# Final feed-forward stage: the ternary activation turn moves from the tensor engine to 2-byte DMA transposes issued by sync, with new staging views and schedule offsets

A Trainium2 kernel in raw Bass, reviewed for correctness before it was run.

## The reference

~~~python
import numpy as np
import jax
import jax.numpy as jnp
def _softmax(x, axis=-1):
    return jax.nn.softmax(x, axis=axis)
def _gelu(x):
    return jax.nn.gelu(x, approximate=True)
def _silu(x):
    return jax.nn.silu(x)
def _sigmoid(x):
    return jax.nn.sigmoid(x)
def _layernorm(x, axis=-1, eps=1e-05):
    m = jnp.mean(x, axis=axis, keepdims=True)
    v = jnp.var(x, axis=axis, keepdims=True)
    return (x - m) / jnp.sqrt(v + eps)
def _scatter_add(tgt, idx, src, axis=0):
    return tgt.at[idx].add(src)
def _segment_sum(src, seg, n):
    return jax.ops.segment_sum(src, seg, n)
kernel_name = 'mk_seq_postln_d1_jaxref_r4_49c945'
def setup_inputs(seed: int=0):
    np.random.seed(seed)
    _w = jnp.asarray
    def _L0_attn_setup():
        import jax, jax.numpy as jnp
        import numpy as np
        DIM_MODEL = 512
        DQK = 64
        DV = 64
        NUM_HEADS = 32
        NUM_GROUPS = 8
        H_PER_G = NUM_HEADS // NUM_GROUPS
        ROPE_THETA = 10000.0
        RMS_EPS = 1e-06
        def _rope(x):
            d = x.shape[-1]
            s = x.shape[-2]
            inv_freq = 1.0 / ROPE_THETA ** (jnp.arange(0, d, 2, dtype=jnp.float32) / d)
            ang = jnp.arange(s, dtype=jnp.float32)[:, None] * inv_freq[None, :]
            cos, sin = (jnp.cos(ang), jnp.sin(ang))
            x1, x2 = (x[..., :d // 2], x[..., d // 2:])
            return jnp.concatenate([x1 * cos - x2 * sin, x2 * cos + x1 * sin], axis=-1)
        key = jax.random.key(seed)
        k1, k2, k3 = jax.random.split(key, 3)
        b, s = (2, 512)
        concat = NUM_HEADS * DQK + NUM_GROUPS * (DQK + DV)
        x = jax.random.normal(k1, (b, s, DIM_MODEL), dtype=jnp.float32)
        w_in = jax.random.normal(k2, (concat, DIM_MODEL), dtype=jnp.float32) * DIM_MODEL ** (-0.5)
        w_out = jax.random.normal(k3, (DIM_MODEL, NUM_HEADS * DV), dtype=jnp.float32) * (NUM_HEADS * DV) ** (-0.5)
        rms_w = jnp.ones((DIM_MODEL,), dtype=jnp.float32)
        return {'x': x, 'w_in': w_in, 'w_out': w_out, 'rms_w': rms_w}
    _L0_attn_in = _L0_attn_setup()
    def _L0_ffn_setup():
        import jax, jax.numpy as jnp
        import numpy as np
        def ternary_quantize(t, threshold, scale):
            return jnp.where(t > threshold, scale, jnp.where(t < -threshold, -scale, 0.0)).astype(t.dtype)
        key = jax.random.key(seed)
        k1, k2, k3 = jax.random.split(key, 3)
        B, S, D = (4, 1024, 512)
        x = jax.random.normal(k1, (B, S, D), dtype=jnp.float32)
        weight = jax.random.normal(k2, (D, D), dtype=jnp.float32) * 0.02
        rram_variation = jax.random.normal(k3, (D, D), dtype=jnp.float32) * 0.05
        return {'x': x, 'weight': weight, 'rram_variation': rram_variation}
    _L0_ffn_in = _L0_ffn_setup()
    _d = {'L0_attn_x': _L0_attn_in['x'], 'L0_attn_w_in': _L0_attn_in['w_in'], 'L0_attn_w_out': _L0_attn_in['w_out'], 'L0_attn_rms_w': _L0_attn_in['rms_w'], 'L0_ffn_weight': _L0_ffn_in['weight'], 'L0_ffn_rram_variation': _L0_ffn_in['rram_variation']}
    _x0 = _d['L0_attn_x']
    _d['L0_attn_x'] = jax.random.normal(jax.random.fold_in(jax.random.key(seed), 1), (2, 1024, 512), dtype=_x0.dtype)
    del _x0
    return _d
def reference(L0_attn_x, L0_attn_w_in, L0_attn_w_out, L0_attn_rms_w, L0_ffn_weight, L0_ffn_rram_variation):
    def _L0_attn_ref(x, w_in, w_out, rms_w):
        import jax, jax.numpy as jnp
        import numpy as np
        DIM_MODEL = 512
        DQK = 64
        DV = 64
        NUM_HEADS = 32
        NUM_GROUPS = 8
        H_PER_G = NUM_HEADS // NUM_GROUPS
        ROPE_THETA = 10000.0
        RMS_EPS = 1e-06
        def _rope(x):
            d = x.shape[-1]
            s = x.shape[-2]
            inv_freq = 1.0 / ROPE_THETA ** (jnp.arange(0, d, 2, dtype=jnp.float32) / d)
            ang = jnp.arange(s, dtype=jnp.float32)[:, None] * inv_freq[None, :]
            cos, sin = (jnp.cos(ang), jnp.sin(ang))
            x1, x2 = (x[..., :d // 2], x[..., d // 2:])
            return jnp.concatenate([x1 * cos - x2 * sin, x2 * cos + x1 * sin], axis=-1)
        b, s, _ = x.shape
        y = x * jax.lax.rsqrt(jnp.mean(x * x, axis=-1, keepdims=True) + RMS_EPS) * rms_w
        y = jnp.einsum('bsm,cm->bsc', y, w_in)
        cq = NUM_HEADS * DQK
        ck = NUM_GROUPS * DQK
        q, k, v = (y[..., :cq], y[..., cq:cq + ck], y[..., cq + ck:])
        q = q.reshape(b, s, NUM_GROUPS, H_PER_G, DQK).transpose(0, 2, 3, 1, 4)
        k = k.reshape(b, s, NUM_GROUPS, DQK).transpose(0, 2, 1, 3)[:, :, None]
        v = v.reshape(b, s, NUM_GROUPS, DV).transpose(0, 2, 1, 3)[:, :, None]
        q = _rope(q)
        k = _rope(k)
        qk = jnp.einsum('bghsd,bgxpd->bghsp', q, k) * DQK ** (-0.5)
        causal = jnp.tril(jnp.ones((s, s), dtype=bool))
        qk = jnp.where(causal, qk, -jnp.inf)
        attn = jax.nn.softmax(qk, axis=-1)
        o = jnp.einsum('bghsp,bgxpd->bghsd', attn, v)
        o = o.transpose(0, 3, 1, 2, 4).reshape(b, s, NUM_HEADS * DV)
        y = jnp.einsum('bsc,mc->bsm', o, w_out)
        return x + y
    def _L0_ffn_ref(x, weight, rram_variation):
        import jax, jax.numpy as jnp
        import numpy as np
        def ternary_quantize(t, threshold, scale):
            return jnp.where(t > threshold, scale, jnp.where(t < -threshold, -scale, 0.0)).astype(t.dtype)
        TH_X, SC_X = (0.33, 0.5)
        TH_W, SC_W = (0.2, 0.6)
        x_q = ternary_quantize(x, TH_X, SC_X)
        w_q = ternary_quantize(weight, TH_W, SC_W)
        w_rram = w_q + rram_variation
        return jnp.einsum('bsd,od->bso', x_q, w_rram)
    x = L0_attn_x
    x = _layernorm(x + _L0_attn_ref(x, L0_attn_w_in, L0_attn_w_out, L0_attn_rms_w), axis=-1)
    x = _layernorm(x + _L0_ffn_ref(x, L0_ffn_weight, L0_ffn_rram_variation), axis=-1)
    return x
_drawn_inputs = setup_inputs
def setup_inputs(seed=0):
    import zlib
    import numpy as np
    out = dict(_drawn_inputs(seed))
    spreads = {'L0_attn_rms_w': (1.0, 0.2)}
    factors = {}
    for name, (base, spread) in spreads.items():
        noise = np.random.default_rng([zlib.crc32(name.encode()), seed]).standard_normal(out[name].shape)
        drawn = base * np.exp(spread * noise) if base else spread * noise
        out[name] = jnp.asarray(drawn.astype(out[name].dtype))
    for name, factor in factors.items():
        out[name] = (out[name] * factor).astype(out[name].dtype)
    return out
~~~

## The kernel before

This version passed the check below.

Parts that the change does not touch are left out, as marked.

~~~python
from contextlib import ExitStack
import concourse.bass as bass
from concourse import mybir
F32 = mybir.dt.float32
F32R = mybir.dt.float32r
BF16 = mybir.dt.bfloat16
ALU = mybir.AluOpType
ACT = mybir.ActivationFunctionType
AX_X = mybir.AxisListType.X
P = 128
DH = 64
NG = 8
HG = 4
BANK = 512
MASKED = -1e30
ROPE_THETA = 10000.0
RMS_EPS = 1e-6
LN_EPS = 1e-5
TH_X, SC_X = 0.33, 0.5
TH_W, SC_W = 0.2, 0.6
NT = 8
HALF = NT // 2
CHUNKS = 12
UNITS = NT * (NT + 1) // 2
BODY = 2 * UNITS
KEYS = NT * P
P_SLOTS = 15
P_BASE = (0, 1, 3, 7, 0, 9, 0, 7)
PLACE = (1, 2, 0)
SCORED = (0, 4, 8, 12, 16, 24, 32, 40, 48)
P_AFTER = ((-1, 6), (-1, 6), (-1, 6), (-1, 7), (0, 2), (0, 3), (0, 4), (0, 5))
X_KINDS = ("pj", "vt", "op", "norm", "tern", "ffn")
RING = 2
STEPS = 8
FIRST_TILES = 8
POOL_TILES = 14
def first_unit(s):
    return s * (s + 1) // 2
def score_steps(s):
    if s < HALF:
        return [(h, 0) for h in range(HG)]
    return [(h, c) for pair in (0, 2) for c in range(2) for h in (pair, pair + 1)]
def k_slots(b, half):
    return 0 if half else HALF + HALF * (b % 2)
def swaps(n):
    return sum(32 if m % 3 == 0 else 64 for m in range(n, -1, -2))
class Plan:
    def __init__(self, slots, units):
        self.units = units
        self.ahead = [[] for _ in range(slots)]
        self.behind = [[] for _ in range(slots)]
    def number(self):
# ... lines 53 to 58 left out
FIRST = (
# ... lines 60 to 68 left out
OPENING = dict(
    SCORES=(
# ... lines 71 to 85 left out
    PROJECT=(
# ... lines 87 to 92 left out
    SQUARES=(0, 3),
    NORMS=(
        (20, 24), (26, 34), (36, 41), (42, 44), (49, 57), (65, 97), (107, 136), (151, 167)
    ),
    W_OUT=(10, 20),
    LOAD=213,
    W_IN=(296, 296, 300, 300),
    OUTPUT=(
# ... lines 101 to 104 left out
MIDDLE = dict(
    SCORES=(
# ... lines 107 to 121 left out
    PROJECT=(
# ... lines 123 to 127 left out
    W_OUT=(51, 51),
    LOAD=177,
    W_IN=(255, 260, 287, 294),
    OUTPUT=(
# ... lines 132 to 135 left out
FINAL = dict(
    SCORES=(
# ... lines 138 to 151 left out
    PROJECT=(
# ... lines 153 to 155 left out
    W_OUT=(29, 30),
    FFN_IN=(
        (254, 314), (322, 334), (344, 366), (374, 388)
    ),
    OUTPUT=(
        (17, 20, 21, 28), (23, 24, 25, 52), (22, 22, 32, 60), (38, 50, 58, 68), (39, 42, 58, 75), (22, 33, 62, 87),
        (22, 31, 38, 77), (14, 32, 50, 83), (13, 29, 32, 46), (26, 28, 54, 71), (37, 52, 69, 81), (51, 54, 67, 91),
        (53, 56, 64, 109), (28, 31, 85, 107), (51, 54, 65, 88), (20, 24, 33, 62), (22, 22, 37, 68)
    ),
    LAYER=(
        (347, 392, 408, 416, 416, 418, 470), (380, 394, 415, 429, 442, 444, 474), (386, 425, 438, 444, 448, 456, 482),
        (403, 435, 448, 454, 483, 484, 520), (410, 438, 470, 495, 511, 515, 543), (416, 452, 496, 517, 522, 524, 557),
        (451, 481, 500, 521, 524, 529, 559), (472, 496, 515, 528, 537, 543, 603), (493, 511, 535, 566, 571, 572, 607),
        (531, 554, 569, 572, 581, 588, 623), (538, 564, 575, 582, 588, 605, 632), (559, 570, 589, 591, 603, 617, 642),
        (560, 586, 614, 620, 625, 631, 642), (569, 604, 621, 630, 645, 654, 669), (615, 622, 640, 650, 652, 686, 687),
        (637, 653, 655, 661, 664, 687, 687)
    ))
def body_plan(opening, last):
    plan = Plan(BODY + (15 if last else 0), BODY)
    at_pass = OPENING if opening else FINAL if last else MIDDLE
    placed = []
    def put(at, e):
        placed.append((at, len(placed), e))
    for b, s in [(0, s) for s in range(2, NT)] + [(1, s) for s in range(NT)] + (
            [] if last else [(2, 0), (2, 1)]):
        scores, exps, norm, spread = at_pass["SCORES"][b * NT + s - 2]
        for at, (h, c) in zip(scores, score_steps(s)):
            put(at, ("sc", b, s, h, c))
        for h in range(HG):
            put(exps[h], ("ex", b, s, h))
        put(norm, ("rc", b, s))
        put(spread, ("rs", b, s))
    for n, (chunks, turn) in enumerate(at_pass["PROJECT"], 0 if opening else 1):
        b, half = divmod(n + 1, 2)
        for c, places in zip((2, 0, 1), chunks):
            for kind, at in zip(("pj", "sw", "ro", "hl"), places):
                put(at, (kind, b, half, c))
        put(turn, ("vt", b, half))
    if opening:
        for n, at in enumerate(at_pass["SQUARES"]):
            put(at, ("sq", FIRST_TILES // 4 + n))
        for n, (scaled, turned) in enumerate(at_pass["NORMS"]):
            put(scaled, ("xn", FIRST_TILES + n))
            put(turned, ("norm", FIRST_TILES + n))
    for c, at in enumerate(at_pass["W_OUT"]):
        put(at, ("wo", c))
    if not last:
        put(at_pass["LOAD"], ("lw",))
        for c, at in enumerate(at_pass["W_IN"]):
            put(at, ("w", c))
    else:
        for n, (loaded, turned) in enumerate(at_pass["FFN_IN"]):
            put(loaded, ("fl", n))
            put(turned, ("fw", n))
        for t in range(2 * NT):
            for kind, at in zip(("ln", "x1", "tn", "tern", "ffn", "res", "out"), at_pass["LAYER"][t]):
                put(at, (kind, t))
    for b, s in [(-1, NT - 1)] + [(b, s) for b in range(2) for s in range(NT)]:
        end = b * UNITS + first_unit(s + 1) - 1
        if (b, s) == (-1, NT - 1) and opening or (b, s) == (1, NT - 1) and not last:
            continue
        for kind, lag in zip(("oe", "on", "oh", "op"), at_pass["OUTPUT"][b * NT + s + 1]):
            put(STEPS * end + lag, (kind, b, s))
    for at, _, e in sorted(placed):
        slot, step = divmod(at, STEPS)
        (plan.ahead if step < STEPS // 2 else plan.behind)[slot].append(e)
    return plan.number()
def first_plan():
    plan = Plan(1, 0)
    plan.ahead[0] = list(FIRST)
    return plan.number()
def seq_block(nc, x, w_in, w_out, rms_w, ffn_w, ffn_r, cos, sin, ident_d, tri_d, row_d, out):
    B, S, D = x.shape
    TT = B * S // P
    KC = D // P
    QC = HG * DH
    WC = QC + 2 * DH
    NQ = NG * QC
    assert B == 2 and S == NT * P and D == BANK and WC <= BANK
    LAST = NG - 1
# ... lines 236 to 243 left out
    with ExitStack() as ctx:
        def sb(name, shape, dt=F32):
            return ctx.enter_context(nc.sbuf_tensor(name, shape, dt))
        def ps(name):
            return ctx.enter_context(nc.psum_tensor(name, [P, BANK], F32))
        def sem(name):
            return ctx.enter_context(nc.semaphore(name))
# ... lines 251 to 292 left out
        s_ps = ctx.enter_context(nc.psum_tensor("s", [P, 2 * BANK], F32))
# ... lines 294 to 341 left out
        prob_lo_done = sem("prob_lo_done")
        pv_done = sem("pv_done")
        o_low_done = sem("o_low_done")
        o_raw_done = sem("o_raw_done")
        o_t_done = sem("o_t_done")
        o_hi_done = sem("o_hi_done")
        o_lo_done = sem("o_lo_done")
        acc_done = sem("acc_done")
        stat_done = [sem(f"stat_done{n}") for n in (1, 2)]
        var_done = [sem(f"var_done{n}") for n in (1, 2)]
        inv_step = [sem(f"inv_step{n}") for n in (1, 2)]
        inv_done = [sem(f"inv_done{n}") for n in (1, 2)]
        x1_done = sem("x1_done")
        below_done = sem("below_done")
        tern_done = sem("tern_done")
        xq_done = sem("xq_done")
        x2_done = sem("x2_done")
        out_done = sem("out_done")
        stored = sem("stored")
        block = ctx.enter_context(nc.Block())
        met_counts = {}
        def wait(eng, s, g, per_pass, count):
            count += g * per_pass
            if count > met_counts.get((eng, s), 0):
                met_counts[eng, s] = count
                eng.wait_ge(s, count)
        def x_bank(plan, e):
            return x_ps[(plan.base + plan.x[e]) % RING]
        def wait_x_full(eng, plan, g, e):
            wait(eng, x_full, 0, 0, plan.base + plan.x[e] + 1)
            return x_bank(plan, e)
        def wait_x_free(eng, plan, g, e):
            n, past, back = plan.x[e] - RING, plan, 0
            if n < 0:
                if plan is first:
                    return
                past, back = plan.past, 2
            kind, *what = list(past.x)[n]
            if kind == "pj":
                b, half, c = what
                wait(eng, flat_done, g, CHUNKS, chunk(b - back, half, c) + 1)
            elif kind == "vt":
                wait(eng, v_done, g, 4, 2 * (what[0] - back) + what[1] + 1)
            elif kind == "op":
                wait(eng, acc_done, g, 2 * NT, (what[0] - back) * NT + what[1] + 1)
            elif kind == "norm":
                eng.wait_ge(y_lo_done, what[0] + 1)
            elif kind == "tern":
                eng.wait_ge(xq_done, what[0] + 1)
            elif kind == "ffn":
                eng.wait_ge(x2_done, what[0] + 1)
        def chunk(b, half, c):
            return 3 * (2 * b + half) + PLACE[c]
        def scored(b, s, h=0, c=0):
            return b * SCORED[NT] + SCORED[s] + score_steps(s).index((h, c))
        STEPS_MADE = 2 * SCORED[NT]
        def unit_of(u):
            b, u = divmod(u, UNITS)
            s = max(s for s in range(NT) if first_unit(s) <= u)
            return b, s, u - first_unit(s)
        def over_bodies(eng, one):
            for g, plan in enumerate(plans, -1):
                one(g, plan)
        def scratch(n):
            return prob[:, n * BANK:(n + 1) * BANK]
        def tern_tile(t):
            return raw[:, t % 3, :]
        def xn_tile(t):
            return scratch(9 + t % 3) if t < FIRST_TILES else raw[:, 2, :]
        def prob_row(s, h):
            start, cols = P_BASE[s] * BANK, (s + 1) * P
            return prob[:, start + h * cols:start + (h + 1) * cols]
        def below(eng, t):
            if t < 3:
                eng.wait_ge(ffn_lo_done, KC)
            else:
                eng.wait_ge(xq_done, t - 2)
            eng.tensor_scalar(tern_tile(t), acc[:, t, :], -TH_X, None, ALU.is_lt).then_inc(below_done, 1)
        def xq_tile(t):
            return yt_hi[:, :, D + (t % 2) * P:D + (t % 2 + 1) * P]
        def q_half(half):
            return slice(half * BANK, (half + 1) * BANK)
        def k_half(b, half):
            return slice(k_slots(b, half) * P, (k_slots(b, half) + HALF) * P)
        @block.sync
        def _(sp):
            def load_x(n):
                sp.dma_start(acc[:, 4 * n:4 * n + 4, :], x_v[:, 4 * n:4 * n + 4, :]).then_inc(x_in[n], 16)
            def load_win(g):
                sp.dma_start(win_raw[:, :, :], w_in[g]).then_inc(win_in, 16)
            def load_wout(g):
                sp.dma_start(wout_raw[:, :, :], w_out[g]).then_inc(wout_in, 16)
            for t in range(4):
                sp.dma_start(acc[:, t, :], x_v[:, t, :]).then_inc(x_tile_in[t], 16)
            sp.dma_start(ident[:, :], ident_d).then_inc(ident_in, 16)
            load_win(0)
            sp.dma_start(rms[:, :], rms_w).then_inc(rms_in, 16)
            sp.dma_start(scratch(13)[:, 0:P], tri_d).then_inc(consts_in, 16)
            for half in range(2):
                load_x(2 * half + 1)
                sp.dma_start(cos_sb[:, q_half(half)], cos[:, q_half(half)]).then_inc(table_in[half], 16)
                sp.dma_start(sin_sb[:, q_half(half)], sin[:, q_half(half)]).then_inc(table_in[half], 16)
                if half == 0:
                    load_x(2)
            def store(t):
                sp.wait_ge(out_done, t + 1)
                sp.dma_start(out_v[:, t, :], acc[:, t, :]).then_inc(stored, 16)
            def one(g, plan):
                for u in range(len(plan.ahead)):
                    for e in plan.ahead[u] + plan.behind[u]:
                        if e[0] == "rc":
                            _, b, s = e
                            kk = b * NT + s
                            n = kk % 2
                            wait(sp, rows_done, g, 2 * NT, kk + 1)
                            wait(sp, spread_in[n], g, 16 * NT, 16 * (kk // 2))
                            for i in range(4):
                                sp.dma_start(row_d[n, :, i * 32:(i + 1) * 32], turned[i * 32:i * 32 + HG, n, :]
                                             ).then_inc(row_in[n], 16)
                        elif e[0] == "rs":
                            _, b, s = e
                            kk = b * NT + s
                            n = kk % 2
                            wait(sp, row_in[n], g, 64 * NT, 64 * (kk // 2 + 1))
                            wait(sp, o_t_done, g, 2 * NT, kk - 1)
                            rows = row_d[n].rearrange("(a c) q -> a (c q)", a=2).unsqueeze(1).to_broadcast([2, DH, 2 * P])
                            sp.dma_start(spread[:, n, :, :].rearrange("p c q -> p (c q)"), rows
                                         ).then_inc(spread_in[n], 16)
                        elif e[0] == "sw":
                            n = chunk(*e[1:])
                            wait(sp, flat_done, g, CHUNKS, n + 1)
                            for i in range(4 if e[3] < 2 else 2):
                                sp.dma_start(swapped[i * 32:(i + 1) * 32, n % 2, :],
                                             flat[(i ^ 1) * 32:((i ^ 1) + 1) * 32, n % 2, :]
                                             ).then_inc(swapped_in[n % 2], 16)
                        elif e == ("lw",) and plan is not final:
                            wait(sp, wout_done, g, 2, 2)
                            if plan is opening:
                                sp.wait_ge(y_lo_done, TT)
                            load_win(g + 1)
                        elif e == ("w", 3):
                            wait(sp, win_done, g, 4, 8)
                            load_wout(g + 1)
                        elif e[0] == "out":
                            store(e[1])
                        elif e[0] == "fl":
                            n = e[1]
                            sp.wait_ge(wout_done, 2 * NG)
                            if n:
                                sp.wait_ge(ffn_w_done, n)
                            sp.dma_start(raw[:, 0, :], ffn_w[n * P:(n + 1) * P, :]).then_inc(ffn_in[0], 16)
                            sp.dma_start(raw[:, 1, :], ffn_r[n * P:(n + 1) * P, :]).then_inc(ffn_in[1], 16)
            over_bodies(sp, one)
            sp.wait_ge(stored, 16 * TT)
        @block.gpsimd
        def _(pool):
            pool.memset(recip[:, :, :], 0.0).then_inc(consts_set, 1)
            pool.memset(neg_half[:, :], -0.5).then_inc(consts_set, 1)
            pool.memset(mask[:, 0:KEYS - P], 0.0).then_inc(consts_set, 1)
            def inverse_std(n, t):
                inv = inv_std[:, n, t % 4:t % 4 + 1]
# ... lines 503 to 512 left out
            def pool_idle(g, e):
                kind, *what = e
                if kind == "ro":
                    wait(pool, roped, g, CHUNKS, chunk(*what) + 1)
                elif kind == "on":
                    wait(pool, o_t_done, g, 2 * NT, what[0] * NT + what[1] + 1)
                elif kind == "oh":
                    wait(pool, o_lo_done, g, 2 * NT, what[0] * NT + what[1] + 1)
                elif kind == "sq":
                    pool.wait_ge(rstd_done, what[0] + 1)
                elif kind == "fl":
                    pool.wait_ge(ffn_w_done, what[0] + 1)
                elif kind == "x1":
                    pool.wait_ge(below_done, min(what[0] + 1, POOL_TILES))
                elif kind in ("ln", "res"):
                    n = ("ln", "res").index(kind)
                    pool.wait_ge(inv_done[n], (what[0] + 1) * 2)
            def one(g, plan):
                before = None
                for u in range(len(plan.ahead)):
                    for e in plan.ahead[u] + plan.behind[u]:
# ... lines 534 to 536 left out
                        if e[0] == "fl":
# ... lines 538 to 549 left out
                            pool.wait_ge(tern_step, 3 * n + 3)
                            pool.tensor_tensor(raw[:, 2, :], raw[:, 2, :], raw[:, 1, :], ALU.add).then_inc(ffn_w_done, 1)
                        elif e[0] == "x1":
                            t = e[1]
# ... lines 554 to 603 left out
                            kk = b * NT + s
                            wait(pool, o_raw_done, g, 2 * NT, kk + 1)
                            wait(pool, spread_in[kk % 2], g, 16 * NT, 16 * (kk // 2 + 1))
                            pool.tensor_tensor(o_raw[:, :, :], o_raw[:, :, :], spread[:, kk % 2, :, :], ALU.mult
                                               ).then_inc(o_t_done, 1)
                        elif e[0] == "oh":
                            _, b, s = e
                            kk = b * NT + s
                            wait(pool, o_hi_done, g, 2 * NT, kk + 1)
                            pool.tensor_tensor(o_lo[:, :, :], o_raw[:, :, :], o_hi[:, :, :].bitcast(F32), ALU.subtract
                                               ).then_inc(o_lo_done, 1)
                        before = e
            over_bodies(pool, one)
        @block.scalar
        def _(act):
            def move_ternary(t, bank):
                if t >= 2:
                    act.wait_ge(x2_done, t - 1)
                act.activation(xq_tile(t), bank[:, :].rearrange("p (k q) -> p k q", k=KC), ACT.Copy
                               ).then_inc(xq_done, 1)
            def normalise(n, t):
                act.wait_ge(inv_done[n], t * 2 + 2)
                act.activation(acc[:, t, :], acc[:, t, :], ACT.Identity, bias=shift[:, n, t % 4:t % 4 + 1],
                               scale=inv_std[:, n, t % 4:t % 4 + 1]).then_inc((x1_done, out_done)[n], 1)
            def one(g, plan):
                for u in range(len(plan.ahead)):
                    if u < plan.units:
                        wait(act, t_done, g, BODY, u + 1)
                        wait(act, pv_done, g, BODY, u - 1)
                        act.activation(prob_hi[:, u % 2, :], t_ps[u % 2][:, :], ACT.Copy).then_inc(prob_hi_done, 1)
                    for e in plan.ahead[u] + plan.behind[u]:
                        if e[0] == "tern":
                            move_ternary(e[1], wait_x_full(act, plan, g, e))
                        elif e[0] == "x1":
                            normalise(0, e[1])
                        elif e[0] == "out":
                            normalise(1, e[1])
                        elif e[0] == "sq":
                            if e[1]:
                                act.wait_ge(x_in[e[1]], 16)
                            for t in range(4 * e[1], 4 * e[1] + 4):
                                if t < 4:
                                    act.wait_ge(x_tile_in[t], 16)
                                if t:
                                    act.wait_ge(ss_done, t)
                                act.activation(scratch(12), acc[:, t, :], ACT.Square, accum_out=ss[:, t:t + 1]
                                               ).then_inc(ss_done, 1)
                        elif e[0] == "norm":
                            t = e[1]
                            bank = wait_x_full(act, plan, g, e)
                            act.activation(yt_hi[:, :, t * P:(t + 1) * P],
                                           bank[:, :].rearrange("p (k q) -> p k q", k=KC), ACT.Copy
# ... lines 656 to 670 left out
                        elif e[0] == "wo":
                            wait(act, wout_in, g, 16, 16)
                            if plan is not opening:
                                wait_x_full(act, plan, g, ("op", -1, NT - 1))
                            act.activation(wout_hi[:, e[1], :], wout_raw[:, e[1], :], ACT.Copy).then_inc(wout_hi_done, 1)
                        elif e[0] == "fw":
                            act.wait_ge(ffn_w_done, e[1] + 1)
                            act.activation(ffn_hi[:, e[1], :], raw[:, 2, :], ACT.Copy).then_inc(ffn_hi_done, 1)
                        elif e[0] == "pj":
                            _, b, half, c = e
                            n = chunk(b, half, c)
                            bank = wait_x_full(act, plan, g, e)
                            wait(act, parts_done, g, CHUNKS, n - 1)
                            if n % 3 == 2:
                                wait(act, v_hi_done, g, 4, 2 * b + half + 1)
                            act.activation(flat[:, n % 2, :], bank[:, :], ACT.Copy).then_inc(flat_done, 1)
                        elif e[0] == "hl":
                            _, b, half, c = e
# ... lines 689 to 691 left out
                            if c < 2:
                                wait(act, sc_full, g, STEPS_MADE, (b - 1) * SCORED[NT] + SCORED[HALF * (half + 1)])
                                act.activation(q_t[0:DH, 2 * c, at], x[0:DH, :], ACT.Copy)
                                act.activation(q_t[DH:P, 2 * c + 1, at], x[DH:P, :], ACT.Copy).then_inc(parts_hi, 1)
                            else:
                                wait(act, sc_full, g, STEPS_MADE, (b if half else b - 1) * SCORED[NT])
                                for rows in (slice(0, DH), slice(DH, P)):
                                    mm = act.activation(k_t[rows, 0, k_half(b, half)], x[0:DH, :], ACT.Copy)
                                mm.then_inc(parts_hi, 1)
                        elif e[0] == "oe":
                            _, b, s = e
                            k = b * NT + s
                            wait(act, pv_done, g, BODY, b * UNITS + first_unit(s + 1))
                            wait(act, o_raw_done, g, 2 * NT, k)
                            act.activation(o_low[:, :], ot_ps[k % 2][DH:P, :], ACT.Copy).then_inc(o_low_done, 1)
                        elif e[0] == "oh":
                            _, b, s = e
                            kk = b * NT + s
                            wait(act, o_t_done, g, 2 * NT, kk + 1)
                            wait(act, acc_done, g, 2 * NT, kk)
                            act.activation(o_hi[:, :, :], o_raw[:, :, :], ACT.Copy).then_inc(o_hi_done, 1)
            over_bodies(act, one)
        @block.vector
        def _(dve):
# ... lines 716 to 722 left out
            def ternary(t):
# ... lines 724 to 727 left out
                dve.scalar_tensor_tensor(out=tern_tile(t), in0=acc[:, t, :], scalar=TH_X, in1=tern_tile(t),
                                         op0=ALU.is_gt, op1=ALU.subtract).then_inc(tern_done, 1)
            def residual(t, bank):
                dve.scalar_tensor_tensor(out=acc[:, t, :], in0=bank[:, :], scalar=SC_X, in1=acc[:, t, :],
                                         op0=ALU.mult, op1=ALU.add).then_inc(x2_done, 1)
            def one(g, plan):
                def events(some):
                    for e in some:
# ... lines 736 to 741 left out
                        elif e[0] == "res":
                            residual(e[1], wait_x_full(dve, plan, g, ("ffn", e[1])))
                            dve.wait_ge(x2_done, e[1] + 1)
                            statistics(1, e[1])
# ... lines 746 to 797 left out
                        elif e[0] == "sc":
# ... lines 799 to 802 left out
                            back, last = P_AFTER[s]
                            wait(dve, t_done, g, BODY, (b + back) * UNITS + first_unit(last + 1))
                            wait(dve, sc_full, g, STEPS_MADE, n + 1)
                            least = neg_max[:, kk % 4, h:h + 1] if c == s // HALF else low_max[:, h:h + 1]
# ... lines 807 to 838 left out
                        elif e[0] == "vt":
                            _, b, half = e
                            hh, some = 2 * b + half, slice(HALF * half, HALF * (half + 1))
                            v = wait_x_full(dve, plan, g, e)[:, :].rearrange("p (t d) -> p t d", t=HALF)[:, :, DH:P]
                            wait(dve, pv_done, g, BODY, (b - 1) * UNITS)
                            dve.tensor_copy(v_sb[:, b % 2, some, 0:DH], v).then_inc(v_hi_done, 1)
                            wait(dve, v_hi_done, g, 4, hh + 1)
# ... lines 846 to 856 left out
                        elif e[0] == "op":
                            _, b, s = e
                            bank = wait_x_full(dve, plan, g, e)
                            tile = acc[:, (b * NT + s) % TT, :]
                            wait(dve, acc_done, g, 2 * NT, (b - 1) * NT + s)
                            if plan is opening:
                                dve.scalar_tensor_tensor(out=tile, in0=tile, scalar=2.0, in1=bank[:, :], op0=ALU.mult,
                                                         op1=ALU.add).then_inc(acc_done, 1)
                            else:
                                dve.tensor_tensor(tile, tile, bank[:, :], ALU.add).then_inc(acc_done, 1)
                for u in range(len(plan.ahead)):
                    events(plan.ahead[u])
                    if u < plan.units:
                        wait(dve, prob_hi_done, g, BODY, u + 1)
                        wait(dve, pv_done, g, BODY, u - 1)
                        dve.tensor_tensor(prob_lo[:, u % 2, :], t_ps[u % 2][:, :], prob_hi[:, u % 2, :].bitcast(F32),
                                          ALU.subtract).then_inc(prob_lo_done, 1)
                    events(plan.behind[u])
            over_bodies(dve, one)
        @block.tensor
        def _(pe):
            pe.wait_ge(ident_in, 16)
            def turn_ternary(t, bank):
                pe.wait_ge(tern_done, t + 1)
                for c in range(KC):
                    mm = pe.transpose(bank[:, c * P:(c + 1) * P], tern_tile(t)[:, c * P:(c + 1) * P], ident[:, :])
                return mm
            def feed_forward(t, bank):
                pe.wait_ge(xq_done, t + 1)
                for c in range(KC):
                    for w in (ffn_hi, ffn_lo):
                        mm = pe.matmul(bank[:, :], xq_tile(t)[:, c, :], w[:, c, :], start=(c == 0 and w is ffn_hi),
                                       stop=(c == KC - 1 and w is ffn_lo))
                return mm
            def one(g, plan):
                def values(u):
                    b, s, j = unit_of(u)
                    k = b * NT + s
                    wait(pe, prob_hi_done, g, BODY, u + 1)
                    if j == 0:
                        wait(pe, o_raw_done, g, 2 * NT, k - 1)
                    values_t = v_sb[:, b % 2, j, :]
                    pe.matmul(ot_ps[k % 2][:, :], values_t, prob_hi[:, u % 2, :], start=(j == 0), stop=False)
                    wait(pe, prob_lo_done, g, BODY, u + 1)
                    pe.matmul(ot_ps[k % 2][:, :], values_t, prob_lo[:, u % 2, :], start=False, stop=(j == s)
                              ).then_inc(pv_done, 1)
                def events(some):
                    for e in some:
                        if e[0] in X_KINDS:
                            wait_x_free(pe, plan, g, e)
                            bank = x_bank(plan, e)
                        if e[0] == "tern":
                            turn_ternary(e[1], bank).then_inc(x_full, 1)
                        elif e[0] == "ffn":
                            if e[1] == 0:
                                pe.wait_ge(ffn_lo_done, KC)
                            feed_forward(e[1], bank).then_inc(x_full, 1)
                        elif e[0] == "norm":
                            t = e[1]
                            pe.wait_ge(xn_done, t + 1)
                            for k in range(KC):
                                mm = pe.transpose(bank[:, k * P:(k + 1) * P], xn_tile(t)[:, k * P:(k + 1) * P],
                                                  ident[:, :])
                            mm.then_inc(x_full, 1)
                        elif e[0] == "sc":
                            _, b, s, h, c = e
                            n = scored(b, s, h, c)
                            cols, off = min(BANK, (s + 1) * P - c * BANK), n % 2 * BANK
                            keys = k_slots(b, c) * P
                            wait(pe, parts_done, g, CHUNKS, chunk(b, s // HALF, h // 2) + 1)
                            wait(pe, max_done, g, STEPS_MADE, n - 1)
                            for part in range(2):
                                mm = pe.matmul(s_ps[:, off:off + cols], q_t[:, h, s * P:(s + 1) * P],
                                               k_t[:, part, keys:keys + cols], start=(part == 0), stop=(part == 1))
                            mm.then_inc(sc_full, 1)
                        elif e[0] == "pj":
                            _, b, half, c = e
                            wait(pe, win_done, g, 4, 8 if b == 2 else 4)
                            start = (b % 2) * NT + half * HALF
                            if plan is first or plan is opening and b < 2:
                                pe.wait_ge(y_lo_done, start + HALF)
                            at, some = slice(start * P, (start + HALF) * P), slice(c * P, (c + 1) * P)
                            for k in range(KC):
                                for n, (w, y) in enumerate(((win_hi, yt_hi), (win_hi, yt_lo), (win_lo, yt_hi))):
                                    mm = pe.matmul(bank[:, :], w[:, k, some], y[:, k, at],
                                                   start=(k == 0 and n == 0), stop=(k == KC - 1 and n == 2))
                            mm.then_inc(x_full, 1)
                        elif e[0] == "vt":
                            _, b, half = e
                            n = chunk(b, half, 2)
                            wait(pe, roped, g, CHUNKS, n + 1)
                            for i in range(HALF):
                                mm = pe.transpose(bank[:, i * P:(i + 1) * P], flat[:, n % 2, i * P:(i + 1) * P],
                                                  ident[:, :])
                            mm.then_inc(x_full, 1)
                        elif e[0] == "op":
                            _, b, s = e
                            wait(pe, wout_done, g, 2, 2 if b >= 0 else 0)
                            wait(pe, o_hi_done, g, 2 * NT, b * NT + s + 1)
                            wait(pe, o_lo_done, g, 2 * NT, b * NT + s + 1)
                            for c in range(2):
                                for n, (o, w) in enumerate(((o_hi, wout_hi), (o_hi, wout_lo), (o_lo, wout_hi))):
                                    mm = pe.matmul(bank[:, :], o[:, c, :], w[:, c, :], start=(c == 0 and n == 0),
                                                   stop=(c == 1 and n == 2))
                            mm.then_inc(x_full, 1)
                if plan is opening:
                    pe.wait_ge(consts_set, 3)
                for u in range(len(plan.ahead)):
                    if u < plan.units:
                        b, s, j = unit_of(u)
                        if j == 0:
                            wait(pe, ex_done, g, 2 * NT * HG, (b * NT + s + 1) * HG)
                            wait(pe, v_done, g, 4, 2 * b + s // HALF + 1)
                        wait(pe, prob_lo_done, g, BODY, u - 1)
                        for h in range(HG):
                            mm = pe.transpose(t_ps[u % 2][:, h * P:(h + 1) * P],
                                              prob_row(s, h)[:, j * P:(j + 1) * P], ident[:, :])
                        mm.then_inc(t_done, 1)
                    events(plan.ahead[u])
                    events(plan.behind[u])
# ... lines 977 to 979 left out
_INS = ["L0_attn_x", "L0_attn_w_in", "L0_attn_w_out", "L0_attn_rms_w", "L0_ffn_weight", "L0_ffn_rram_variation"]
def shape_constants(seq):
# ... lines 982 to 988 left out
    return {
        "cos_dram": np.ascontiguousarray(np.tile(cos.T, (4, 1))),
        "sin_dram": np.ascontiguousarray(np.tile(np.concatenate([-sin.T, sin.T], 0), (2, 1))),
# ... lines 992 to 1003 left out
def kernel(**inputs):
# ... lines 1005 to 1015 left out
    args = [nc.dram_tensor(n, a.shape, mybir.dt.from_np(a.dtype), kind="ExternalInput").ap() for n, a in arrays.items()]
    args.append(nc.dram_tensor("recip_rows", [2, HG, P], F32).ap())
    args.append(nc.dram_tensor("out", shape, F32, kind="ExternalOutput").ap())
# ... lines 1019 to 1021 left out
~~~

## The change

The change takes the four per-tile transposes of the ternary activations off the tensor engine and out of the two-bank PSUM ring. The values -1, 0 and 1 are exact in bf16, so each `raw` slot now holds the ternary tile in its first half and the turned tile in its second half. One DMA transpose on the sync queue moves one to the other. ScalarE then widens the turned tile into `xq_tile`, and the plan delays `ffn`, `res` and `out` to cover the DMA latency.

~~~diff
--- before.py
+++ after.py
@@ -28,13 +28,14 @@
 P_BASE = (0, 1, 3, 7, 0, 9, 0, 7)
 PLACE = (1, 2, 0)
 SCORED = (0, 4, 8, 12, 16, 24, 32, 40, 48)
 P_AFTER = ((-1, 6), (-1, 6), (-1, 6), (-1, 7), (0, 2), (0, 3), (0, 4), (0, 5))
-X_KINDS = ("pj", "vt", "op", "norm", "tern", "ffn")
+X_KINDS = ("pj", "vt", "op", "norm", "ffn")
 RING = 2
 STEPS = 8
 FIRST_TILES = 8
 POOL_TILES = 14
+TURN_STEPS = 10
 def first_unit(s):
     return s * (s + 1) // 2
 def score_steps(s):
     if s < HALF:
@@ -170,9 +171,9 @@
         (560, 586, 614, 620, 625, 631, 642), (569, 604, 621, 630, 645, 654, 669), (615, 622, 640, 650, 652, 686, 687),
         (637, 653, 655, 661, 664, 687, 687)
     ))
 def body_plan(opening, last):
-    plan = Plan(BODY + (15 if last else 0), BODY)
+    plan = Plan(BODY + (20 if last else 0), BODY)
     at_pass = OPENING if opening else FINAL if last else MIDDLE
     placed = []
     def put(at, e):
         placed.append((at, len(placed), e))
@@ -207,9 +208,13 @@
         for n, (loaded, turned) in enumerate(at_pass["FFN_IN"]):
             put(loaded, ("fl", n))
             put(turned, ("fw", n))
         for t in range(2 * NT):
-            for kind, at in zip(("ln", "x1", "tn", "tern", "ffn", "res", "out"), at_pass["LAYER"][t]):
+            ln, x1, tn, tern, ffn, res, stored = at_pass["LAYER"][t]
+            ffn = max(ffn, tern + TURN_STEPS)
+            res = max(res, ffn + 6)
+            for kind, at in zip(("ln", "x1", "tn", "tern", "ffn", "res", "out"),
+                                (ln, x1, tn, tern, ffn, res, max(stored, res + 20))):
                 put(at, (kind, t))
     for b, s in [(-1, NT - 1)] + [(b, s) for b in range(2) for s in range(NT)]:
         end = b * UNITS + first_unit(s + 1) - 1
         if (b, s) == (-1, NT - 1) and opening or (b, s) == (1, NT - 1) and not last:
@@ -353,8 +358,9 @@
         inv_done = [sem(f"inv_done{n}") for n in (1, 2)]
         x1_done = sem("x1_done")
         below_done = sem("below_done")
         tern_done = sem("tern_done")
+        tern_turned = sem("tern_turned")
         xq_done = sem("xq_done")
         x2_done = sem("x2_done")
         out_done = sem("out_done")
         stored = sem("stored")
@@ -385,10 +391,8 @@
             elif kind == "op":
                 wait(eng, acc_done, g, 2 * NT, (what[0] - back) * NT + what[1] + 1)
             elif kind == "norm":
                 eng.wait_ge(y_lo_done, what[0] + 1)
-            elif kind == "tern":
-                eng.wait_ge(xq_done, what[0] + 1)
             elif kind == "ffn":
                 eng.wait_ge(x2_done, what[0] + 1)
         def chunk(b, half, c):
             return 3 * (2 * b + half) + PLACE[c]
@@ -404,9 +408,11 @@
                 one(g, plan)
         def scratch(n):
             return prob[:, n * BANK:(n + 1) * BANK]
         def tern_tile(t):
-            return raw[:, t % 3, :]
+            return raw[:, t % 3, 0:D // 2].bitcast(BF16)
+        def turned_tile(t):
+            return raw[:, t % 3, D // 2:D].bitcast(BF16).rearrange("p (k q) -> p k q", k=KC)
         def xn_tile(t):
             return scratch(9 + t % 3) if t < FIRST_TILES else raw[:, 2, :]
         def prob_row(s, h):
             start, cols = P_BASE[s] * BANK, (s + 1) * P
@@ -483,8 +489,12 @@
                             wait(sp, win_done, g, 4, 8)
                             load_wout(g + 1)
                         elif e[0] == "out":
                             store(e[1])
+                        elif e[0] == "tern":
+                            t = e[1]
+                            sp.wait_ge(tern_done, t + 1)
+                            sp.dma_start_transpose(turned_tile(t), tern_tile(t)).then_inc(tern_turned, 16)
                         elif e[0] == "fl":
                             n = e[1]
                             sp.wait_ge(wout_done, 2 * NG)
                             if n:
@@ -615,13 +625,13 @@
                         before = e
             over_bodies(pool, one)
         @block.scalar
         def _(act):
-            def move_ternary(t, bank):
+            def move_ternary(t):
                 if t >= 2:
                     act.wait_ge(x2_done, t - 1)
-                act.activation(xq_tile(t), bank[:, :].rearrange("p (k q) -> p k q", k=KC), ACT.Copy
-                               ).then_inc(xq_done, 1)
+                act.wait_ge(tern_turned, 16 * (t + 1))
+                act.activation(xq_tile(t), turned_tile(t), ACT.Copy).then_inc(xq_done, 1)
             def normalise(n, t):
                 act.wait_ge(inv_done[n], t * 2 + 2)
                 act.activation(acc[:, t, :], acc[:, t, :], ACT.Identity, bias=shift[:, n, t % 4:t % 4 + 1],
                                scale=inv_std[:, n, t % 4:t % 4 + 1]).then_inc((x1_done, out_done)[n], 1)
@@ -631,10 +641,10 @@
                         wait(act, t_done, g, BODY, u + 1)
                         wait(act, pv_done, g, BODY, u - 1)
                         act.activation(prob_hi[:, u % 2, :], t_ps[u % 2][:, :], ACT.Copy).then_inc(prob_hi_done, 1)
                     for e in plan.ahead[u] + plan.behind[u]:
-                        if e[0] == "tern":
-                            move_ternary(e[1], wait_x_full(act, plan, g, e))
+                        if e[0] == "ffn":
+                            move_ternary(e[1])
                         elif e[0] == "x1":
                             normalise(0, e[1])
                         elif e[0] == "out":
                             normalise(1, e[1])
@@ -875,13 +885,8 @@
             over_bodies(dve, one)
         @block.tensor
         def _(pe):
             pe.wait_ge(ident_in, 16)
-            def turn_ternary(t, bank):
-                pe.wait_ge(tern_done, t + 1)
-                for c in range(KC):
-                    mm = pe.transpose(bank[:, c * P:(c + 1) * P], tern_tile(t)[:, c * P:(c + 1) * P], ident[:, :])
-                return mm
             def feed_forward(t, bank):
                 pe.wait_ge(xq_done, t + 1)
                 for c in range(KC):
                     for w in (ffn_hi, ffn_lo):
@@ -904,11 +909,9 @@
                     for e in some:
                         if e[0] in X_KINDS:
                             wait_x_free(pe, plan, g, e)
                             bank = x_bank(plan, e)
-                        if e[0] == "tern":
-                            turn_ternary(e[1], bank).then_inc(x_full, 1)
-                        elif e[0] == "ffn":
+                        if e[0] == "ffn":
                             if e[1] == 0:
                                 pe.wait_ge(ffn_lo_done, KC)
                             feed_forward(e[1], bank).then_inc(x_full, 1)
                         elif e[0] == "norm":
~~~

## The check

The check is the build for the chip, then a run in the instruction-level simulator with its race detector on. The run must end, and the outputs must be finite and agree with the reference within bounds. The ways it can end:

A. it passes
B. a data race: two accesses to the same memory (SBUF, PSUM or DRAM) that nothing orders, a PSUM bank conflict among them
C. a semaphore race: a wait that different increments can meet, or an increment or clear that is not ordered with a wait and can change what the wait sees
D. deadlock or hang: instructions wait on each other for ever, whether the build finds the cycle, the simulator stops, or the run times out
E. NaN or inf turns up in an output or on the way
F. wrong values: finite, but they differ from the reference by more than the check allows
G. a read of memory that was never written or still holds another tile's data, or an access out of bounds
H. the build refuses the kernel: no space, an operand or instruction that the hardware rules do not allow, or a check of the builder such as low-precision accumulation
I. the chip stops the program with an error

## The review, before the run

**Semaphore `tern_turned` (highest risk).** Sync issues `sp.dma_start_transpose(turned_tile(t), tern_tile(t)).then_inc(tern_turned, 16)` for all 16 tiles. ScalarE waits at intermediate values with `act.wait_ge(tern_turned, 16 * (t + 1))`. This is sound only if transpose t+1 cannot start before transpose t has landed.

Sync's only guard is `sp.wait_ge(tern_done, t + 1)`. `tern_done` comes from DVE, which runs ahead:
- `tn` events for tiles 0 and 1 stand at 408 and 415, while `res` of tile 0 is now at 432. So `ternary(1)` depends on nothing that follows transpose 0.
- The only feedback is in `below`: `eng.wait_ge(xq_done, t - 2)`, apart from what the order of events on DVE or sync adds for some tiles. By that wait, tile t+1 needs only tile t-2 to have been moved.
- Up to three transposes can be outstanding on this semaphore. Tiles 5, 6 and 7 are issued at 517, 521 and 528, and ScalarE waits for tile 5 only at 527.

The wait for 96 on tile 5 can thus be met partly by increments from tile 6. The Trainium skill's DMA page says that a DMA's 16 increments come from engines finishing independently, that completion is not FIFO per issuing engine, and that each in-flight slot needs its own semaphore. Sharing a queue does not close this.

The older code avoids the pattern:
- `spread_in[n]`, `row_in[n]` and `swapped_in[n % 2]` are split by parity.
- `x_tile_in[t]` is one per load, and `ffn_in` is split in two.
- `stored` is shared but read only at its final total.

`tern_turned` is the exception and deserves the least trust. Three semaphores indexed by `t % 3` would fit the existing feedback.

**Buffer `raw`.** The halves are disjoint: fp32 columns 0:256 and 256:512, each 512 bf16. If the completion wait were sound, reuse would be ordered: transpose t, `xq_done`, `below(t + 3)`, `tern_done`, transpose t+3. Tiles 0 to 2 wait `ffn_lo_done >= KC`, so the weight staging is finished. With the ambiguous wait, ScalarE may read `turned_tile(t)` early, so a data race report is the second possibility.

**PSUM ring.** `tern` leaves `X_KINDS`, `wait_x_free` and `wait_x_full` together. The tight stretch is ffn5 527, ffn6 531, op(1,5) 536, ffn7 538. The op needs res5 at 533 and ffn7 needs res6 at 537; both come earlier in DVE order. Safe.

**Deadlock.** Tiles are now moved at `ffn` time, so Pool's `below` can block past its own step:
- x1(7) at 496 waits for ffn4 at 511, with on(1,5) at 502 queued behind it. ScalarE's oh(1,5) is at 513, after ffn4.
- x1(8) at 511 waits for ffn5 at 527 and delays Pool's oh(1,5). DVE may stall at oe(1,6), 524. ScalarE's oe(1,6) needs `o_raw_done >= 14`, set by oe(1,5), and `pv_done` for units that come before it, so it still reaches ffn5.
- Tiles 4, 5, 6 and 11 have no Pool event in the gap.

No cycle was found. `xq_tile` reuse is still held by `x2_done >= t - 1`, for example res5 at 533 before ffn7 at 538.

**Plan length.** The latest event is 707 and 92 slots give 736 steps. Safe.

**Numerics and layout.** The ternary values are exact in bf16. The old bank held `tern[q, k*128+d]` at `[d, k, q]`. The new view gives the same result if a three-dimensional destination means 128-row blocks with k outermost. That reading, and whether the builder accepts the shape and the `bitcast`, is not shown. The stated hardware limits are met: 2-byte dtype, 128 partitions, SBUF destination, sync queue.

**Transpose streams.** All transposes are issued from sync, so no second transposing stream appears in the code shown.

Chances: A 16%, B 9%, C 54%, D 4%, E 1%, F 5%, G 1%, H 9%, I 1%.

Forecast: C

## The result

The version failed with a semaphore race.

~~~text
SemaphoreRace: Activation (I-7951) waits for semaphore $175 tern_turned >= 16, which can be met by SP (I-1648) (incremented it to 16) and also by SP (I-1656) (incremented it to 32): on hardware the wait may pass after either.
~~~

## The repair

A later version passed the same check. Against the failing version:

~~~diff
--- before.py
+++ after.py
@@ -353,19 +353,19 @@
         o_lo_done = sem("o_lo_done")
         acc_done = sem("acc_done")
         stat_done = [sem(f"stat_done{n}") for n in (1, 2)]
         var_done = [sem(f"var_done{n}") for n in (1, 2)]
         inv_step = [sem(f"inv_step{n}") for n in (1, 2)]
         inv_done = [sem(f"inv_done{n}") for n in (1, 2)]
         x1_done = sem("x1_done")
         below_done = sem("below_done")
         tern_done = sem("tern_done")
-        tern_turned = sem("tern_turned")
+        tern_turned = [sem(f"tern_turned{n}") for n in range(3)]
         xq_done = sem("xq_done")
         x2_done = sem("x2_done")
         out_done = sem("out_done")
         stored = sem("stored")
         block = ctx.enter_context(nc.Block())
         met_counts = {}
         def wait(eng, s, g, per_pass, count):
             count += g * per_pass
             if count > met_counts.get((eng, s), 0):
@@ -487,19 +487,19 @@
                             load_win(g + 1)
                         elif e == ("w", 3):
                             wait(sp, win_done, g, 4, 8)
                             load_wout(g + 1)
                         elif e[0] == "out":
                             store(e[1])
                         elif e[0] == "tern":
                             t = e[1]
                             sp.wait_ge(tern_done, t + 1)
-                            sp.dma_start_transpose(turned_tile(t), tern_tile(t)).then_inc(tern_turned, 16)
+                            sp.dma_start_transpose(turned_tile(t), tern_tile(t)).then_inc(tern_turned[t % 3], 16)
                         elif e[0] == "fl":
                             n = e[1]
                             sp.wait_ge(wout_done, 2 * NG)
                             if n:
                                 sp.wait_ge(ffn_w_done, n)
                             sp.dma_start(raw[:, 0, :], ffn_w[n * P:(n + 1) * P, :]).then_inc(ffn_in[0], 16)
                             sp.dma_start(raw[:, 1, :], ffn_r[n * P:(n + 1) * P, :]).then_inc(ffn_in[1], 16)
             over_bodies(sp, one)
             sp.wait_ge(stored, 16 * TT)
@@ -623,19 +623,19 @@
                             pool.tensor_tensor(o_lo[:, :, :], o_raw[:, :, :], o_hi[:, :, :].bitcast(F32), ALU.subtract
                                                ).then_inc(o_lo_done, 1)
                         before = e
             over_bodies(pool, one)
         @block.scalar
         def _(act):
             def move_ternary(t):
                 if t >= 2:
                     act.wait_ge(x2_done, t - 1)
-                act.wait_ge(tern_turned, 16 * (t + 1))
+                act.wait_ge(tern_turned[t % 3], 16 * (t // 3 + 1))
                 act.activation(xq_tile(t), turned_tile(t), ACT.Copy).then_inc(xq_done, 1)
             def normalise(n, t):
                 act.wait_ge(inv_done[n], t * 2 + 2)
                 act.activation(acc[:, t, :], acc[:, t, :], ACT.Identity, bias=shift[:, n, t % 4:t % 4 + 1],
                                scale=inv_std[:, n, t % 4:t % 4 + 1]).then_inc((x1_done, out_done)[n], 1)
             def one(g, plan):
                 for u in range(len(plan.ahead)):
                     if u < plan.units:
                         wait(act, t_done, g, BODY, u + 1)
~~~

## Why

The fault is one semaphore that counts several transposes in flight, read at intermediate values.

Sync issues `sp.dma_start_transpose(turned_tile(t), tern_tile(t)).then_inc(tern_turned, 16)` once per tile. ScalarE reads the running total with `act.wait_ge(tern_turned, 16 * (t + 1))`.

The message can be tied to tiles by counting. The threshold is 16 only for t = 0, so the wait is tile 0's. Sync issues the transposes in tile order (tiles 0 and 1 stand at plan steps 416 and 429). The increments to 16 and to 32 are therefore tiles 0 and 1.

Nothing holds transpose 1 back until ScalarE has passed its wait for tile 0:

- The one wait in sync's `tern` branch is `sp.wait_ge(tern_done, t + 1)`, so for transpose 1 that branch asks for the second ternary tile from DVE and nothing else.
- In DVE's order that tile (`tn` at 415) comes before the residual of tile 0, now at 432. DVE has not yet waited for anything that depends on tile 0 having been moved.
- `below` makes tiles 0 to 2 wait only for `ffn_lo_done`. From tile 3 on it waits for `xq_done` at t - 2, which leaves up to three tiles between transpose and move.

Both transposes can thus be outstanding when ScalarE waits for 16. Each raises the same semaphore by 16 in parts that land separately, and a total of 16 does not say whose parts arrived. The later thresholds are intermediate values too, except the last, 256, which is the final total; the tool named the first. Not every one is exposed: sync's store of tile 4 (step 543) stands before transpose 8 and waits for an `out_done` that ScalarE raises after moving tile 7 (step 538).

The repair changes three lines. `tern_turned` becomes a list of three. The transpose increments `tern_turned[t % 3]`. ScalarE waits for `tern_turned[t % 3]` at `16 * (t // 3 + 1)`.

The counts agree. Class 0 holds tiles 0, 3, 6, 9, 12 and 15, six transposes or 96, and tile 15 waits for 16 * 6 = 96. Classes 1 and 2 hold five tiles each, 80, and their last waits are for 80.

This cures the fault and does not merely silence the check. The next user of a semaphore is tile t + 3, whose `below` waits for `xq_done` at t + 1. The increment that reaches t + 1 belongs to the move of tile t, which ScalarE issues after its `tern_turned` wait. So transpose t + 3 cannot start until the wait for tile t has passed, and each semaphore has at most one transpose in flight. Two links, where `below` is called and that `ternary` waits for `below_done`, lie in lines left out; the passing run agrees with them. The modulus 3 matches the three `raw` slots and this feedback distance. Two semaphores would need tile t + 2 to be held back by the move of tile t; `below` does not do that, though the order of events on DVE or sync does it for some tiles (not run).

The repair leaves alone the two bf16 views in `raw`, `TURN_STEPS` and the other plan offsets, the removal of `tern` from `X_KINDS` and the widening copy into `xq_tile`. The later version passed with them, so they were not the cause.

The evidence does not settle whether the failing version would have given wrong values, or whether a data race on `turned_tile` would have been reported had the semaphore check not spoken first.

## On a chip

It could do harm on a chip: ScalarE could pass its wait on tile 0 with some of tile 1's increments and copy parts of `turned_tile(0)` that have not landed. This rests on the Trainium skill, page "DMA: Bandwidth & Descriptors", which says that two DMAs in flight on one semaphore can satisfy a wait early and reports stale partitions from this on trn2 in one test program. No chip run of this kernel is shown.

## The review in hindsight

The review named the cause, the letter and the repair. The deciding step was to ask what holds transpose t + 1 back until transpose t has been consumed. It found "The only feedback is in `below`: `eng.wait_ge(xq_done, t - 2)`" and drew from it "Up to three transposes can be outstanding on this semaphore". Comparing `tern_turned` with the older semaphores it lists, which are split (by parity, per load or per source) or read at a final total, pointed the same way.

One weakness is in the worked example. "Tiles 5, 6 and 7 are issued at 517, 521 and 528, and ScalarE waits for tile 5 only at 527" treats plan steps as times across engines. They give the order within each engine, not times across engines, and 528 is not even before 527. The missing ordering proves the fault without those numbers, and tiles 0 and 1, already in the review's first bullet, were the pair the tool reported.

The doubt about layout and about the `bitcast` view was fair to leave open. The later version passed with those lines unchanged.

## What to carry to other kernels

When a handoff through a compute engine becomes a DMA, find how many of those DMAs can be in flight before the consumer passes its wait. If it is more than one and the consumer waits at a running total, give each in-flight slot its own semaphore, and check that a slot's next DMA is held back until the wait on its last one has passed. Choose the number of semaphores from the feedback that really holds back the producer: here `below` lets three tiles be outstanding, and the version with three semaphores passed. Issuing the DMAs from one queue does not order their completions.
